# A change to a kernel

A Trainium2 kernel in raw Bass. Each change is traced through the code before it is run; then its result is given, and at the end why.

## The inputs

From the reference program:

~~~python
kernel_name = 'mk_prb_d1_jaxref_r8_6e9a6e'
~~~

The reference program's inputs, by name, type and shape:

~~~text
L0_attn_x: float32 [16, 256, 256]
L0_attn_wq: float32 [256, 256]
L0_attn_wk: float32 [256, 256]
L0_attn_wv: float32 [256, 256]
L0_attn_wo: float32 [256, 256]
L0_attn_fq1_w: float32 [16, 16]
L0_attn_fq1_b: float32 [16]
L0_attn_fq2_w: float32 [16, 16]
L0_attn_fq2_b: float32 [16]
L0_attn_fk1_w: float32 [16, 16]
L0_attn_fk1_b: float32 [16]
L0_attn_fk2_w: float32 [16, 16]
L0_attn_fk2_b: float32 [16]
L0_attn_norm_w: float32 [16]
L0_ffn_router_w: float32 [8, 256]
L0_ffn_gate_w: float32 [8, 512, 256]
L0_ffn_up_w: float32 [8, 512, 256]
L0_ffn_down_w: float32 [8, 256, 512]
~~~

## The kernel

This version passes the check below. Parts that the changes do not touch are left out, as marked.

~~~python
from contextlib import ExitStack
import concourse.bass as bass
from concourse import mybir
from concourse.alu_op_type import AluOpType as ALU
F32 = mybir.dt.float32
F32R = mybir.dt.float32r
BF16 = mybir.dt.bfloat16
I32 = mybir.dt.int32
U32 = mybir.dt.uint32
ACT = mybir.ActivationFunctionType
X_AXIS = mybir.AxisListType.X
P = 128
NT = 4096
D = 256
KC = D // P
BLK = 512
NBLK = NT // BLK
TT = BLK // P
DK = 16
HH = P // DK
PAIRS = HH // 2
NE = 8
# ... lines 23 to 27 left out
AUG = D + NE
FT = 256
SUB = FT // P
MAX_TILES = NT // FT
WE = KC * NI * 2 + IC * D
# ... lines 33 to 38 stand in the diff
        self.eng, self.sem, self.base, self.n = eng, sem, base, 0
    def link(self, ins):
# ... lines 41 to 47 stand in the diff
            return ctx.enter_context(nc.sbuf_tensor(name, shape, dt))
        def ps(name, shape, dt=F32):
            return ctx.enter_context(nc.psum_tensor(name, shape, dt))
# ... lines 51 to 56 left out
        ident = sb("ident", [P, P])
        head_mask = sb("head_mask", [P, HH, DK])
        head_mean = sb("head_mean", [P, P])
        causal = sb("causal", [P, P])
        before = sb("before", [P, P], BF16)
        ones_bf = sb("ones_bf", [P, P], BF16)
# ... lines 63 to 65 left out
        lower_e = sb("lower_e", [P, NE, NE])
        parity = sb("parity", [P, 2])
        parity_b = sb("parity_b", [P, 2])
        eps = sb("eps", [P, 1])
        bq2 = sb("bq2", [P, 1])
# ... lines 71 to 81 stand in the diff
        w_lo = [sb(f"w_lo{i}", [P, WE], F32R) for i in range(2)]
        base = sb("base", [P, TT + 1, NE])
        from_end = sb("from_end", [P, TT])
        tile_no = sb("tile_no", [P, TT])
        idx_acc = sb("idx_acc", [P, NE, 2, NT // P])
# ... lines 87 to 89 left out
        def sb1(name, shape, dt=F32):
            return ph1.enter_context(nc.sbuf_tensor(name, shape, dt))
# ... lines 92 to 98 left out
        ln_o = sb1("ln_o", [P, 2, BLK])
        slot_i = sb1("slot_i", [P, TT, NE], I32)
        lo_i = sb1("lo_i", [P, TT, NE], I32)
        xna = sb1("xna", [P, TT, AUG])
        xT_hi = sb1("xT_hi", [P, KC, BLK], F32R)
        xT_lo = sb1("xT_lo", [P, KC, BLK], F32R)
        t2q = sb1("t2q", [P, 2, BLK])
        t2k = sb1("t2k", [P, 2, 2, BLK])
        q = sb1("q", [P, 2, BLK])
        kz = sb1("kz", [P, 2, 2, BLK])
        kf = sb1("kf", [P, 2, 2, P])
# ... lines 110 to 116 stand in the diff
        on_hi = sb1("on_hi", [P, 2, BLK], F32R)
        on_lo = sb1("on_lo", [P, 2, BLK], F32R)
        xr = sb1("xr", [P, TT, D])
        yout = sb1("yout", [P, TT, D])
        lg = sb1("lg", [P, TT, NE])
# ... lines 122 to 130 left out
        sel = sb1("sel", [P, TT, NE], BF16)
# ... lines 132 to 135 left out
        oh_hi = sb1("oh_hi", [P, TT * NE, NT // P])
        oh_rhs = sb1("oh_rhs", [P, TT * NE, 2, NT // P], BF16)
# ... lines 138 to 146 left out
        gT_hi = sb2("gT_hi", [P, KC, FT], F32R)
        gT_lo = sb2("gT_lo", [P, KC, FT], F32R)
        sg = sb2("sg", [P, IC, FT])
        h = sb2("h", [P, IC, FT])
        h_hi = sb2("h_hi", [P, IC, FT], F32R)
# ... lines 152 to 162 stand in the diff
                 "gi_step gathered xg_free ghi_ok glo_ok gu_ps silu_ok h_free hhi_ok hlo_ok y_ps ya_ok yd_ok "
# ... lines 164 to 177 stand in the diff
        block = ctx.enter_context(nc.Block())
        @block.sync
# ... lines 180 to 188 stand in the diff
                if not last:
                    sp.wait_ge(xn_ok, s + 1)
                    sp.dma_start(xa[:, :, :], x_blk[s + 1]).then_inc(x_in, DMA)
                sp.wait_ge(o_free, 2 * s + 2)
                sp.dma_start(xr[:, :, :], x_blk[s]).then_inc(xr_in, DMA)
                sp.wait_ge(w_ok, s + 1)
                sp.dma_start(table_blk[s], xna[:, :, :]).then_inc(table_in, DMA)
                sp.wait_ge(y_ok, 2 * s + 2)
                sp.dma_start(out_blk[s], yout[:, :, :]).then_inc(yout_free, DMA)
# ... lines 198 to 200 left out
            for e in range(1, NE):
                sp.wait_ge(wsplit, PIECES * e)
                sp.dma_start(w_raw[:, :], wffn[e]).then_inc(w_in, DMA)
        @block.gpsimd
        def _(pool):
            g = nc.gpsimd
            g.memset(ident[:, :], 0.0).then_inc(pool_step, 1)
            g.memset(head_mask[:, :, :], 1.0).then_inc(pool_step, 1)
            g.memset(causal[:, :], 1.0).then_inc(pool_step, 1)
            g.memset(before[:, :], 1.0).then_inc(pool_step, 1)
            g.memset(lower_e[:, :, :], 1.0).then_inc(pool_step, 1)
            pool.wait_ge(pool_step, 5)
# ... lines 213 to 216 left out
            g.affine_select(out=causal[:, :], in_=causal[:, :], compare_op=ALU.is_ge, fill=0.0,
                            base=0, pattern=[[1, P]], channel_multiplier=-1).then_inc(pool_step, 1)
            g.affine_select(out=before[:, :], in_=before[:, :], compare_op=ALU.is_ge, fill=0.0,
                            base=-1, pattern=[[1, P]], channel_multiplier=-1).then_inc(pool_step, 1)
            g.affine_select(out=lower_e[:, :, :], in_=lower_e[:, :, :], compare_op=ALU.is_ge, fill=0.0,
                            base=-1, pattern=[[1, NE], [-1, NE]], channel_multiplier=0).then_inc(pool_step, 1)
            pool.wait_ge(pool_step, 10)
            g.affine_select(out=head_mask[:, :, :], in_=head_mask[:, :, :], compare_op=ALU.is_ge, fill=0.0,
                            base=DK - 1, pattern=[[DK, HH], [0, DK]], channel_multiplier=-1).then_inc(pool_step, 1)
            pool.wait_ge(pool_step, 11)
# ... lines 227 to 238 left out
            g.memset(vz[:, :, :, :, :], 0.0)
            g.memset(yout[:, :, :], 0.0).then_inc(yout_free, DMA)
            g.tensor_scalar(head_mean[:, :], head_mask[:, :, :].rearrange("p h d -> p (h d)"), 1.0 / DK, None,
# ... lines 242 to 254 stand in the diff
                for t in range(TT):
                    last = g.tensor_scalar(oh_rhs[:, t * NE:(t + 1) * NE, 1, :], oh_hi[:, t * NE:(t + 1) * NE, :],
                                           tile_no[:, t:t + 1], None, ALU.mult)
                last.then_inc(oh_ok, 1)
                pool.wait_ge(oh_ok, s + 1)
                pool.sem_inc(pool_gate, 1)
                chain.link(g.tensor_scalar(tile_no[:, :], tile_no[:, :], float(TT), None, ALU.add))
                for half in range(2):
# ... lines 263 to 272 stand in the diff
                wlo = w_lo[par][:, bass.ds(c0, PW)]
                link(g.tensor_copy(whi, raw))
                g.tensor_tensor(wlo, raw, whi.bitcast(F32), ALU.subtract).then_inc(wsplit, 1)
            step = pool.alloc_register("pool_steps")
            pool.reg_mov(step, b_reg)
            def link(ins):
                ins.then_inc(pool_step, 1)
                pool.wait_ge(pool_step, pool.snap(step) + 1)
                pool.reg_add(step, step, 1)
                pool.sem_inc(pool_gate, 1)
            pool.wait_ge(w_in, DMA)
# ... lines 284 to 286 left out
            pool.wait_ge(table_in, DMA * NBLK)
            pool.wait_ge(yout_free, DMA * (NBLK + 1))
# ... lines 289 to 322 left out
            with pool.Fori(0, NE // 2) as ep:
                for par in range(2):
# ... lines 325 to 343 left out
                    for piece in range(1, PIECES):
                        with pool.If(n + PIECES - pool.snap(pieces) < piece + 1):
                            pool.wait_ge(w_free, ep * 2 + (par + 1))
                            pool.wait_ge(w_in, (ep * 2 + (par + 2)) * DMA)
# ... lines 348 to 354 left out
            pool.wait_ge(scattered, (pool.snap(done) + 1) * (SUB * DMA))
        @block.scalar
        def _(act):
            a = nc.scalar
            for f in range(4):
                act.wait_ge(fused_ps, f + 1)
                a.activation(wqk_hi[:, f, :, :].rearrange("p c n -> p (c n)"), A[f][:, :], ACT.Copy).then_inc(setup_act, 1)
            def token_rstd(s):
                act.wait_ge(var_ok, s + 1)
                a.activation(ln_x[:, :], var_eps[:, :], ACT.Ln).then_inc(ln_x_ok, 1)
                act.wait_ge(ln_x_ok, s + 1)
# ... lines 366 to 411 stand in the diff
            done = act.alloc_register("act_tiles")
            act.reg_mov(done, 0)
            def tokens_hi(n):
                act.wait_ge(xg_free, n + 2)
                a.activation(gT_hi[:, :, :].rearrange("p c t -> p (c t)"), A[0][:, :], ACT.Copy).then_inc(ghi_ok, 1)
            tokens_hi(0)
            with act.Fori(0, NE // 2) as ep:
                for par in range(2):
                    n = act.value_load(n_tiles[0:1, bass.ds(ep * 2 + par, 1)], min_val=1, max_val=MAX_TILES)
                    with act.Fori(0, n):
                        t = act.snap(done, min_val=0, max_val=NE * MAX_TILES - 1)
                        for ic in range(IC):
# ... lines 424 to 426 left out
                            a.activation(h_hi[:, ic, :], h[:, ic, :], ACT.Copy).then_inc(hhi_ok, 1)
                        tokens_hi(t + 1)
                        act.wait_ge(y_ps, t * SUB + 1)
                        act.wait_ge(scattered, (t + 3) * (SUB * DMA))
                        a.activation(ybuf[:, 0, :], O[0][:, 0:D], ACT.Copy,
                                     scale=w_tok[:, bass.ds(t * (SUB * NE) + (ep * 2 + par), 1)]).then_inc(ya_ok, 1)
                        act.reg_add(done, done, 1)
        @block.vector
        def _(dve):
            v = nc.vector
            c0 = Chain(dve, setup_dve)
            dve.wait_ge(loads, 3 * DMA)
            dve.wait_ge(masks, 1)
            for f in range(4):
                v.tensor_tensor(feat[:, f, :].rearrange("p (h d) -> p h d", h=HH), head_mask[:, :, :],
                                smalls[:, f * DK:(f + 1) * DK].unsqueeze(1).to_broadcast([P, HH, DK]),
                                ALU.mult).then_inc(feat_ok, 1)
            for par in range(2):
                last = v.tensor_reduce(parity[:, par:par + 1], head_mask[:, par:HH:2, 0:1].rearrange("p h d -> p d h"),
                                       axis=X_AXIS, op=ALU.add)
            c0.link(last)
# ... lines 448 to 460 stand in the diff
                                       wqk_hi[:, f, :, :].rearrange("p c n -> p (c n)").bitcast(F32), ALU.subtract)
                last.then_inc(fused_ok, 1)
            v.memset(mx[:, :], 0.0).then_inc(o_free, 2)
            chain_reg = dve.alloc_register("dve_base")
            dve.reg_mov(chain_reg, 0)
            def norm_stats(s, chain):
                dve.wait_ge(x_in, DMA * s + DMA)
                for t in range(TT):
                    last = v.bn_stats(stats[:, t, :], xa[:, t, :])
                chain.link(last)
                dve.sem_inc(dve_gate, 1)
                for t in range(TT):
                    last = v.bn_aggr(mv[:, t, :], stats[:, t, :])
                chain.link(last)
                v.tensor_scalar(var_eps[:, :], mv[:, :, 1], LN_EPS, None, ALU.add).then_inc(var_ok, 1)
# ... lines 476 to 481 left out
            def norm_apply(s, first=False):
                if not first:
                    dve.wait_ge(table_in, DMA * s)
                    dve.wait_ge(xt_ps, KC * s)
                for t in range(TT):
                    last = v.tensor_scalar(xna[:, t, 0:D], xa[:, t, :], mv[:, t, 0:1], rstd_x[:, t:t + 1],
                                           ALU.subtract, ALU.mult)
                last.then_inc(xn_ok, 1)
# ... lines 490 to 499 stand in the diff
                v.tensor_tensor(ls[:, :, :], lg[:, :, :], mx[:, :].unsqueeze(2).to_broadcast([P, TT, NE]),
                                ALU.subtract).then_inc(ls_ok, 1)
            def softmax_tail(s, chain):
                dve.wait_ge(ex_ok, s + 1)
                chain.link(v.tensor_reduce(sm[:, :], ex[:, :, :], axis=X_AXIS, op=ALU.add))
# ... lines 505 to 516 left out
            def choose(s, chain):
                chain.link(v.tensor_reduce(cum[:, :, :], c_gt[:, :, :, :], axis=X_AXIS, op=ALU.add))
                chain.link(v.tensor_scalar(keep[:, :, :], cum[:, :, :], TOP_P, None, ALU.is_le))
                v.tensor_copy(sel[:, :, :], keep[:, :, :]).then_inc(sel_ok, 1)
                v.tensor_tensor(xna[:, :, D:AUG], pr[:, :, :], keep[:, :, :], ALU.mult).then_inc(w_ok, 1)
            def slots(s, chain):
# ... lines 523 to 526 left out
                v.tensor_tensor(slot[:, :, :], A[2][:, 0:TT * NE].rearrange("p (t e) -> p t e", t=TT),
                                base[:, 0:TT, :], ALU.add).then_inc(rank_ok, 1)
# ... lines 529 to 539 left out
                v.tensor_tensor(oh_hi[:, :, :], hi_iota[:, :].unsqueeze(1).to_broadcast([P, n, NT // P]),
                                hi.unsqueeze(2).to_broadcast([P, n, NT // P]), ALU.is_equal).then_inc(slot_ok, 1)
                v.tensor_scalar(from_end[:, :], from_end[:, :], float(-BLK), None, ALU.add)
                chain.link(v.tensor_copy(base[:, 0, :], base[:, TT, :]))
            def one_hot(s, t):
                ins = v.tensor_tensor(oh_lo[:, t * NE:(t + 1) * NE, :], lo_iota[:, :].unsqueeze(1).to_broadcast([P, NE, P]),
                                      slot_lo[:, t, :].unsqueeze(2).to_broadcast([P, NE, P]), ALU.is_equal)
                if t == TT - 1:
                    ins.then_inc(lo_ok, 1)
            def head_norm(s, half, chain):
                dve.wait_ge(ro_ok, 2 * s + half + 1)
# ... lines 551 to 593 stand in the diff
                v.tensor_tensor(idx_acc[:, :, :, :].rearrange("p e a n -> p (e a n)"),
                                A[3][:, :], idx_acc[:, :, :, :].rearrange("p e a n -> p (e a n)"),
# ... lines 596 to 609 stand in the diff
            chain = Chain(dve, dve_step, None)
            norm_stats(0, chain)
# ... lines 612 to 618 stand in the diff
            block_step(NBLK - 1, True)
            chain = Chain(dve, dve_step, dve.snap(chain_reg))
            dve.wait_ge(idx_ok, NBLK)
            dve.wait_ge(table_in, DMA * NBLK)
            dve.wait_ge(yout_free, DMA * (NBLK + 1))
# ... lines 624 to 637 left out
            def tokens_lo(n):
                dve.wait_ge(ghi_ok, n + 1)
                v.tensor_tensor(gT_lo[:, :, :].rearrange("p c t -> p (c t)"), A[0][:, :],
                                gT_hi[:, :, :].rearrange("p c t -> p (c t)").bitcast(F32), ALU.subtract).then_inc(glo_ok, 1)
# ... lines 642 to 644 left out
            with dve.Fori(0, NE // 2) as ep:
                for par in range(2):
                    n = dve.value_load(n_tiles[0:1, bass.ds(ep * 2 + par, 1)], min_val=1, max_val=MAX_TILES)
                    with dve.Fori(0, n):
                        t = dve.snap(done, min_val=0, max_val=NE * MAX_TILES - 1)
                        for ic in range(IC):
# ... lines 651 to 653 left out
                            v.tensor_tensor(h_lo[:, ic, :], h[:, ic, :], h_hi[:, ic, :].bitcast(F32),
                                            ALU.subtract).then_inc(hlo_ok, 1)
                        tokens_lo(t + 1)
                        dve.wait_ge(y_ps, t * SUB + 2)
                        dve.wait_ge(scattered, (t + 3) * (SUB * DMA))
                        v.tensor_scalar(ybuf[:, 1, :], O[1][:, 0:D],
                                        w_tok[:, bass.ds(t * (SUB * NE) + (NE + par) + ep * 2, 1)], None,
                                        ALU.mult).then_inc(yd_ok, 1)
                        dve.reg_add(done, done, 1)
        @block.tensor
        def _(pe):
            mm = nc.tensor.matmul
            def product(out_ap, l_hi, l_lo, r_hi, r_lo, n, k):
                mm(out_ap, l_hi, r_hi, start=(k == 0), stop=False)
                mm(out_ap, l_hi, r_lo, start=False, stop=False)
                return mm(out_ap, l_lo, r_hi, start=False, stop=(k == n - 1))
            pe.wait_ge(natural, DMA)
            for f in range(4):
                pe.wait_ge(feat_ok, f + 1)
                for kc in range(KC):
                    for hc in range(2):
                        last = mm(A[f][:, kc * D + hc * P:kc * D + hc * P + P], nat[:, f // 2, hc, kc * P:(kc + 1) * P],
                                  feat[:, f, :], start=True, stop=True)
                last.then_inc(fused_ps, 1)
# ... lines 678 to 706 stand in the diff
                    pe.wait_ge(qk_ok, 6 * s + 3 * half + 3)
                rows = slice(32 * g, 32 * g + 32)
                for t in range(2):
# ... lines 710 to 722 stand in the diff
                    tok = slice((2 * b + 1) * P, (2 * b + 2) * P)
                    mm(O[half][:, tok], kv[:, half, b, :], q[:, half, tok], start=True, stop=True, skip_group_check=True)
                pe.wait_ge(s_ok, NGROUP * s + i + 1)
                for t in range(2):
# ... lines 727 to 790 stand in the diff
                    for t in range(TT):
                        n = t * NE + e
# ... lines 793 to 811 stand in the diff
            pe.nop().then_inc(xg_free, 1)
            pe.nop().then_inc(w_free, 1)
            pe.wait_ge(tab_ok, 1)
            pe.wait_ge(o_free, 2 * NBLK + 2)
            done = pe.alloc_register("pe_tiles")
            pe.reg_mov(done, 0)
            def tokens(n):
                pe.wait_ge(gathered, n * (SUB * DMA) + SUB * DMA)
# ... lines 820 to 826 left out
            with pe.Fori(0, NE // 2) as ep:
                for par in range(2):
# ... lines 829 to 831 left out
                    with pe.Fori(0, n):
# ... lines 833 to 845 left out
                        for ic in range(IC):
                            pe.wait_ge(hlo_ok, t * IC + (ic + 1))
                            w = slice(down0 + ic * D, down0 + (ic + 1) * D)
                            for sub in range(SUB):
                                tok = slice(sub * P, (sub + 1) * P)
# ... lines 851 to 855 left out
                    pe.wait_ge(y_ps, pe.snap(done) * SUB)
                    pe.nop().then_inc(w_free, 1)
def kernel(**inputs):
# ... lines 859 to 862 left out
    by_row = lambda w: w.reshape(KC, P, -1).transpose(1, 0, 2)
    heads = lambda v: np.tile(v, (HH, 1))
    arrays = {
        "x": a["x"].reshape(NT, D),
# ... lines 867 to 874 stand in the diff
    }
    arrays = {n: np.ascontiguousarray(v) for n, v in arrays.items()}
    nc = bacc.Bacc("TRN2", target_bir_lowering=False, num_devices=1)
# ... lines 878 to 880 left out
    build(nc, out=out, **args)
    r = run_bass_kernel_spmd(nc, [arrays], core_ids=[0])
    return r.results[0]["out"].reshape(inputs["L0_attn_x"].shape)
~~~

## The check

Each version is built for the chip and then run in the instruction-level simulator with its race detector on. The run must end, and the outputs must be finite and agree with the reference within bounds. A version can fail by a data race, a semaphore race, a deadlock, NaN or inf, wrong values, a read of memory that it has not written, or a refusal by the build. The simulator fills memory that was never written with NaN and refuses most reads of bytes that still belong to an earlier tile.

## Change 1, to the kernel above

~~~diff
--- before.py
+++ after.py
@@ -33,6 +33,7 @@
 PIECES = 4
 PW = WE // PIECES
 NGROUP = 2 * 2 * PAIRS
+NS = 4
 DMA = 16
 class Chain:
     def __init__(self, eng, sem, base=None):
@@ -41,7 +42,7 @@
         ins.then_inc(self.sem, 1)
         self.n += 1
         self.eng.wait_ge(self.sem, self.n if self.base is None else self.base + self.n)
-def build(nc, x, wqk_nat, small, wvo, router, wffn, out):
+def build(nc, x, wqk_nat, small, wvr, wo, wffn, out):
     ctx = ExitStack()
     with ctx:
         def sb(name, shape, dt=F32):
@@ -71,11 +72,10 @@
         smalls = sb("smalls", [P, 4 * DK + 5])
         wqk_hi = sb("wqk_hi", [P, 4, KC, D], F32R)
         wqk_lo = sb("wqk_lo", [P, 4, KC, D], F32R)
-        wvo_hi = sb("wvo_hi", [P, 2, KC, D], F32R)
-        wvo_lo = sb("wvo_lo", [P, 2, KC, D], F32R)
-        rt_raw = sb("rt_raw", [P, KC, NE])
-        rt_hi = sb("rt_hi", [P, KC, NE], F32R)
-        rt_lo = sb("rt_lo", [P, KC, NE], F32R)
+        wvr_hi = sb("wvr_hi", [P, KC, AUG], F32R)
+        wvr_lo = sb("wvr_lo", [P, KC, AUG], F32R)
+        wo_hi = sb("wo_hi", [P, KC, D], F32R)
+        wo_lo = sb("wo_lo", [P, KC, D], F32R)
         feat = sb("feat", [P, 4, P])
         w_raw = sb("w_raw", [P, WE])
         w_hi = [sb(f"w_hi{i}", [P, WE], F32R) for i in range(2)]
@@ -110,7 +110,7 @@
         k_tok = sb1("k_tok", [P, 2, 2, P])
         kv = sb1("kv", [P, 2, 2, P])
         vz = sb1("vz", [P, TT, 2 * PAIRS, 4, DK])
-        s_sb = sb1("s_sb", [P, 2, 4, P])
+        s_sb = sb1("s_sb", [P, NS, 4, P])
         sq = sb1("sq", [P, 2, BLK])
         rstd_o = sb1("rstd_o", [P, 2, BLK])
         on = sb1("on", [P, 2, BLK])
@@ -152,11 +152,14 @@
         h_lo = sb2("h_lo", [P, IC, FT], F32R)
         ybuf = sb2("ybuf", [P, SUB, D])
         w_tok = sb2("w_tok", [P, (NE * MAX_TILES + 1) * SUB * NE])
-        A = [ps(f"A{i}", [P, 512]) for i in range(4)]
+        A_all = ps("A_all", [P, 4, 512])
+        A = [A_all[:, i, :] for i in range(4)]
         S = [ps(f"S{i}", [P, 512]) for i in range(2)]
+        scores_banks = S + A[0:2]
+        values_banks = [A[2], A[3], A[0], A[1]]
         O = [ps(f"O{i}", [P, 512]) for i in range(2)]
         names = ("loads natural masks feat_ok fused_ps fused_ok split_ok setup_dve setup_act "
-                 "x_in xn_ok xt_ps xhi_ok xlo_ok lg_ps lg_ok proj_ps t2_ok qk_ok v_ok kf_ok kt_ps kt_ok kv_ps kv_ok "
+                 "x_in xn_ok xt_ps xhi_ok xlo_ok lg_ok proj_ps t2_ok qk_ok v_ps v_ok kf_ok kt_ps kt_ok kv_ps kv_ok "
                  "s_ps s_ok pv_ps sq_ok ms_ps ro_ok var_ok rs0_ok ln_x_ok ln_o_ok on_ok onhi_ok onlo_ok wo_ps o_free xr_in yout_free y_ok "
                  "ls_ok ex_ok sel_ok rank_ps rank_ok slot_ok lo_ok oh_ok idx_ps idx_ok w_ok table_in "
                  "dve_step pool_step act_step tab_ok w_in wsplit w_free "
@@ -164,14 +167,15 @@
                  "wt_ok scattered pool_gate dve_gate pe_gate")
         sems = {n: sem(n) for n in names.split()}
         (loads, natural, masks, feat_ok, fused_ps, fused_ok, split_ok, setup_dve, setup_act,
-         x_in, xn_ok, xt_ps, xhi_ok, xlo_ok, lg_ps, lg_ok, proj_ps, t2_ok, qk_ok, v_ok, kf_ok, kt_ps, kt_ok, kv_ps, kv_ok,
+         x_in, xn_ok, xt_ps, xhi_ok, xlo_ok, lg_ok, proj_ps, t2_ok, qk_ok, v_ps, v_ok, kf_ok, kt_ps, kt_ok, kv_ps, kv_ok,
          s_ps, s_ok, pv_ps, sq_ok, ms_ps, ro_ok, var_ok, rs0_ok, ln_x_ok, ln_o_ok, on_ok, onhi_ok, onlo_ok, wo_ps, o_free, xr_in, yout_free, y_ok,
          ls_ok, ex_ok, sel_ok, rank_ps, rank_ok, slot_ok, lo_ok, oh_ok, idx_ps, idx_ok, w_ok, table_in,
          dve_step, pool_step, act_step, tab_ok, w_in, wsplit, w_free,
          gi_step, gathered, xg_free, ghi_ok, glo_ok, gu_ps, silu_ok, h_free, hhi_ok, hlo_ok, y_ps, ya_ok, yd_ok,
          wt_ok, scattered, pool_gate, dve_gate, pe_gate) = [sems[n] for n in names.split()]
         nat = w_raw[:, 0:2 * KC * D].rearrange("p (m c k) -> p m c k", m=2, c=KC)
-        vo_raw = w_raw[:, 2 * KC * D:4 * KC * D].rearrange("p (m c k) -> p m c k", m=2, c=KC)
+        wvr_raw = w_raw[:, 2 * KC * D:2 * KC * D + KC * AUG].rearrange("p (c k) -> p c k", c=KC)
+        wo_raw = w_raw[:, 2 * KC * D + KC * AUG:3 * KC * D + KC * AUG].rearrange("p (c k) -> p c k", c=KC)
         down0 = 2 * KC * NI
         def bank_gu(ic):
             return (A[1], A[2], A[3], S[0])[ic]
@@ -180,9 +184,9 @@
         def _(sp):
             sp.dma_start(xa[:, :, :], x_blk[0]).then_inc(x_in, DMA)
             sp.dma_start(smalls[:, :], small).then_inc(loads, DMA)
-            sp.dma_start(rt_raw[:, :, :], router).then_inc(loads, DMA)
             sp.dma_start(nat, wqk_nat).then_inc(natural, DMA)
-            sp.dma_start(vo_raw, wvo).then_inc(loads, DMA)
+            sp.dma_start(wvr_raw, wvr).then_inc(loads, DMA)
+            sp.dma_start(wo_raw, wo).then_inc(loads, DMA)
             sp.wait_ge(split_ok, 2)
             sp.dma_start(w_raw[:, :], wffn[0]).then_inc(w_in, DMA)
             def block_step(s, last):
@@ -242,13 +246,14 @@
                             ALU.mult).then_inc(masks, 1)
             b_reg = pool.alloc_register("pool_base")
             pool.reg_mov(b_reg, 11)
-            def block_step(s):
-                chain = Chain(pool, pool_step, pool.snap(b_reg))
+            def first_keys(s):
                 for half in range(2):
                     pool.wait_ge(qk_ok, 6 * s + 3 * half + 3)
                     first = [kz[:, half, par, :].rearrange("p (b c m) -> p b c m", b=2, c=2)[:, :, 0, :]
                              for par in range(2)]
                     g.tensor_tensor(kf[:, half, :, :], first[0], first[1], ALU.add).then_inc(kf_ok, 1)
+            def block_step(s, last):
+                chain = Chain(pool, pool_step, pool.snap(b_reg))
                 pool.wait_ge(slot_ok, s + 1)
                 pool.sem_inc(pool_gate, 1)
                 g.tensor_scalar(oh_rhs[:, :, 0, :], oh_hi[:, :, :], part[:, 0:1], None, ALU.mult)
@@ -263,10 +268,13 @@
                     pool.wait_ge(onhi_ok, 2 * s + half + 1)
                     g.tensor_tensor(on_lo[:, half, :], on[:, half, :], on_hi[:, half, :].bitcast(F32),
                                     ALU.subtract).then_inc(onlo_ok, 1)
+                if not last:
+                    first_keys(s + 1)
                 pool.reg_add(b_reg, b_reg, chain.n)
+            first_keys(0)
             with pool.Fori(0, NBLK - 1) as s:
-                block_step(s)
-            block_step(NBLK - 1)
+                block_step(s, False)
+            block_step(NBLK - 1, True)
             def split_piece(par, c0):
                 raw = w_raw[:, bass.ds(c0, PW)]
                 whi = w_hi[par][:, bass.ds(c0, PW)]
@@ -366,46 +374,51 @@
                 a.activation(rstd_x[:, :], ln_x[:, :], ACT.Exp, scale=-0.5).then_inc(rs0_ok, 1)
             def head_rstd(s, half):
                 act.wait_ge(ms_ps, 2 * s + half + 1)
-                a.activation(ln_o[:, half, :], (A[0] if half == 0 else A[2])[:, :], ACT.Ln, bias=eps[:, 0:1]).then_inc(ln_o_ok, 1)
+                a.activation(ln_o[:, half, :], A[3 - half][:, :], ACT.Ln, bias=eps[:, 0:1]).then_inc(ln_o_ok, 1)
                 act.wait_ge(ln_o_ok, 2 * s + half + 1)
                 a.activation(rstd_o[:, half, :], ln_o[:, half, :], ACT.Exp, scale=-0.5).then_inc(ro_ok, 1)
+            def heads_hi(s, half):
+                act.wait_ge(on_ok, 2 * s + half + 1)
+                a.activation(on_hi[:, half, :], on[:, half, :], ACT.Copy).then_inc(onhi_ok, 1)
             def front(s):
                 for c in range(KC):
                     act.wait_ge(xt_ps, KC * s + c + 1)
-                    a.activation(xT_hi[:, c, :], A[c][:, :], ACT.Copy).then_inc(xhi_ok, 1)
-            def block_step(s, last):
+                    a.activation(xT_hi[:, c, :], S[c][:, :], ACT.Copy).then_inc(xhi_ok, 1)
+            def second_maps(s):
                 for half in range(2):
-                    act.wait_ge(proj_ps, 6 * s + 2 * half + 1)
-                    if not last or True:
-                        a.activation(t2q[:, half, :], A[1][:, :], ACT.Identity, bias=bq2[:, 0:1],
-                                     scale=DK ** -0.5).then_inc(t2_ok, 1)
-                    act.wait_ge(proj_ps, 6 * s + 2 * half + 2)
+                    act.wait_ge(proj_ps, 4 * s + 2 * half + 1)
+                    a.activation(t2q[:, half, :], A[1][:, :], ACT.Identity, bias=bq2[:, 0:1],
+                                 scale=DK ** -0.5).then_inc(t2_ok, 1)
+                    act.wait_ge(proj_ps, 4 * s + 2 * half + 2)
                     for par in range(2):
                         a.activation(t2k[:, half, par, :], A[3][:, :], ACT.Identity, bias=parity_b[:, par:par + 1],
                                      scale=parity[:, par:par + 1]).then_inc(t2_ok, 1)
-                for i in range(2):
-                    act.wait_ge(proj_ps, 6 * s + 5 + i)
-                    for j in range(2):
-                        o = vz[:, 2 * i + j, :, 0:4:3, :]
-                        last_v = a.activation(o, A[i][:, j * D:(j + 1) * D].rearrange("p (g e d) -> p g e d", e=2, d=DK),
-                                              ACT.Copy)
-                    last_v.then_inc(v_ok, 1)
+            def block_step(s, last):
+                for t in range(TT):
+                    act.wait_ge(v_ps, TT * s + t + 1)
+                    a.activation(vz[:, t, :, 0:4:3, :], values_banks[t][:, 0:D].rearrange("p (g e d) -> p g e d", e=2, d=DK),
+                                 ACT.Copy).then_inc(v_ok, 1)
                 act.wait_ge(kt_ps, s + 1)
                 a.activation(k_tok[:, :, :, :].rearrange("p a b m -> p (a b m)"), A[2][:, :], ACT.Copy).then_inc(kt_ok, 1)
                 act.wait_ge(ls_ok, s + 1)
                 a.activation(ex[:, :, :], ls[:, :, :], ACT.Exp).then_inc(ex_ok, 1)
-                for half in range(2):
-                    act.wait_ge(pv_ps, NGROUP * s + NGROUP // 2 * (half + 1))
-                    a.activation(sq[:, half, :], O[half][:, :], ACT.Square).then_inc(sq_ok, 1)
-                    if half == 1 and not last:
-                        front(s + 1)
-                    head_rstd(s, half)
-                    act.wait_ge(on_ok, 2 * s + half + 1)
-                    a.activation(on_hi[:, half, :], on[:, half, :], ACT.Copy).then_inc(onhi_ok, 1)
-                    if half == 0 and not last:
-                        token_rstd(s + 1)
+                if not last:
+                    token_rstd(s + 1)
+                act.wait_ge(pv_ps, NGROUP * s + NGROUP // 2)
+                a.activation(sq[:, 0, :], O[0][:, :], ACT.Square).then_inc(sq_ok, 1)
+                head_rstd(s, 0)
+                heads_hi(s, 0)
+                if not last:
+                    front(s + 1)
+                act.wait_ge(pv_ps, NGROUP * s + NGROUP)
+                a.activation(sq[:, 1, :], O[1][:, :], ACT.Square).then_inc(sq_ok, 1)
+                head_rstd(s, 1)
+                heads_hi(s, 1)
+                if not last:
+                    second_maps(s + 1)
             token_rstd(0)
             front(0)
+            second_maps(0)
             with act.Fori(0, NBLK - 1) as s:
                 block_step(s, False)
             block_step(NBLK - 1, True)
@@ -448,13 +461,13 @@
             v.tensor_scalar(parity_b[:, :], parity[:, :], smalls[:, 4 * DK + 3:4 * DK + 4], None, ALU.mult)
             v.tensor_scalar(bq2[:, :], smalls[:, 4 * DK + 1:4 * DK + 2], DK ** -0.5, None, ALU.mult)
             for c in range(KC):
-                last = v.tensor_scalar(vo_raw[:, 1, c, :], vo_raw[:, 1, c, :], smalls[:, 4 * DK + 4:4 * DK + 5], None,
+                last = v.tensor_scalar(wo_raw[:, c, :], wo_raw[:, c, :], smalls[:, 4 * DK + 4:4 * DK + 5], None,
                                        ALU.mult)
             c0.link(last)
-            v.tensor_copy(wvo_hi[:, :, :, :], vo_raw)
-            c0.link(v.tensor_copy(rt_hi[:, :, :], rt_raw[:, :, :]))
-            v.tensor_tensor(wvo_lo[:, :, :, :], vo_raw, wvo_hi[:, :, :, :].bitcast(F32), ALU.subtract).then_inc(split_ok, 1)
-            v.tensor_tensor(rt_lo[:, :, :], rt_raw[:, :, :], rt_hi[:, :, :].bitcast(F32), ALU.subtract)
+            v.tensor_copy(wvr_hi[:, :, :], wvr_raw)
+            c0.link(v.tensor_copy(wo_hi[:, :, :], wo_raw))
+            v.tensor_tensor(wvr_lo[:, :, :], wvr_raw, wvr_hi[:, :, :].bitcast(F32), ALU.subtract)
+            v.tensor_tensor(wo_lo[:, :, :], wo_raw, wo_hi[:, :, :].bitcast(F32), ALU.subtract).then_inc(split_ok, 1)
             for f in range(4):
                 dve.wait_ge(setup_act, f + 1)
                 last = v.tensor_tensor(wqk_lo[:, f, :, :].rearrange("p c n -> p (c n)"), A[f][:, :],
@@ -490,10 +503,25 @@
             def front_tail(s):
                 for c in range(KC):
                     dve.wait_ge(xhi_ok, KC * s + c + 1)
-                    v.tensor_tensor(xT_lo[:, c, :], A[c][:, :], xT_hi[:, c, :].bitcast(F32), ALU.subtract).then_inc(xlo_ok, 1)
-            def logits_copy(s, chain):
-                dve.wait_ge(lg_ps, s + 1)
-                v.tensor_copy(lg[:, :, :].rearrange("p t e -> p (t e)"), A[3][:, 0:TT * NE]).then_inc(lg_ok, 1)
+                    v.tensor_tensor(xT_lo[:, c, :], S[c][:, :], xT_hi[:, c, :].bitcast(F32), ALU.subtract).then_inc(xlo_ok, 1)
+            def logits_out(s):
+                dve.wait_ge(v_ok, TT * s + 2)
+                v.tensor_copy(lg[:, 0:2, :], A_all[:, 2:4, D:AUG])
+                dve.wait_ge(v_ok, TT * s + 4)
+                v.tensor_copy(lg[:, 2:4, :], A_all[:, 0:2, D:AUG]).then_inc(lg_ok, 1)
+            def queries_keys(s):
+                for half in range(2):
+                    dve.wait_ge(t2_ok, 6 * s + 3 * half + 1)
+                    v.scalar_tensor_tensor(q[:, half, :], A[0][:, :], smalls[:, 4 * DK:4 * DK + 1], t2q[:, half, :],
+                                           ALU.add, ALU.mult).then_inc(qk_ok, 1)
+                    for par in range(2):
+                        dve.wait_ge(t2_ok, 6 * s + 3 * half + 2 + par)
+                        v.scalar_tensor_tensor(kz[:, half, par, :], A[2][:, :], smalls[:, 4 * DK + 2:4 * DK + 3],
+                                               t2k[:, half, par, :], ALU.add, ALU.mult).then_inc(qk_ok, 1)
+            def masked_scores(s, i):
+                dve.wait_ge(s_ps, NGROUP * s + i + 1)
+                v.tensor_tensor(s_sb[:, i % NS, :, :], scores_banks[i % NS][:, :].rearrange("p (n c) -> p n c", n=4),
+                                causal[:, :].unsqueeze(1).to_broadcast([P, 4, P]), ALU.mult).then_inc(s_ok, 1)
             def softmax_head(s, chain):
                 dve.wait_ge(lg_ok, s + 1)
                 chain.link(v.tensor_reduce(mx[:, :], lg[:, :, :], axis=X_AXIS, op=ALU.max))
@@ -551,43 +579,35 @@
                 v.tensor_tensor(on[:, half, :], O[half][:, :], rstd_o[:, half, :], ALU.mult).then_inc(on_ok, 1)
             def block_step(s, last):
                 chain = Chain(dve, dve_step, dve.snap(chain_reg))
-                for half in range(2):
-                    dve.wait_ge(t2_ok, 6 * s + 3 * half + 1)
-                    v.scalar_tensor_tensor(q[:, half, :], A[0][:, :], smalls[:, 4 * DK:4 * DK + 1], t2q[:, half, :],
-                                           ALU.add, ALU.mult).then_inc(qk_ok, 1)
-                    for par in range(2):
-                        dve.wait_ge(t2_ok, 6 * s + 3 * half + 2 + par)
-                        v.scalar_tensor_tensor(kz[:, half, par, :], A[2][:, :], smalls[:, 4 * DK + 2:4 * DK + 3],
-                                               t2k[:, half, par, :], ALU.add, ALU.mult).then_inc(qk_ok, 1)
-                dve.wait_ge(kv_ps, s + 1)
-                v.tensor_tensor(kv[:, :, :, :].rearrange("p a b m -> p (a b) m"),
-                                A[3][:, :].rearrange("p (n m) -> p n m", n=4),
-                                head_mask[:, :, :].rearrange("p h d -> p (h d)").unsqueeze(1).to_broadcast([P, 4, P]),
-                                ALU.mult).then_inc(kv_ok, 1)
+                logits_out(s)
                 for i in range(NGROUP):
-                    dve.wait_ge(s_ps, NGROUP * s + i + 1)
-                    v.tensor_tensor(s_sb[:, i % 2, :, :], S[i % 2][:, :].rearrange("p (n c) -> p n c", n=4),
-                                    causal[:, :].unsqueeze(1).to_broadcast([P, 4, P]), ALU.mult).then_inc(s_ok, 1)
+                    masked_scores(s, i)
                     if i == 1:
+                        dve.wait_ge(kv_ps, s + 1)
+                        v.tensor_tensor(kv[:, :, :, :].rearrange("p a b m -> p (a b) m"),
+                                        A[3][:, :].rearrange("p (n m) -> p n m", n=4),
+                                        head_mask[:, :, :].rearrange("p h d -> p (h d)").unsqueeze(1).to_broadcast([P, 4, P]),
+                                        ALU.mult).then_inc(kv_ok, 1)
+                    if i == 2:
                         softmax_head(s, chain)
-                    if i == 2:
+                    if i == 3:
                         softmax_tail(s, chain)
-                    if i == 3:
+                    if i == 4:
                         ranked_before(chain)
-                    if i == 4:
+                    if i == 5:
                         choose(s, chain)
-                    if i == 5:
+                    if i == 6 and not last:
+                        norm_stats(s + 1, chain)
+                    if i == 7:
                         slots(s, chain)
-                    if 6 <= i < 6 + TT:
-                        one_hot(s, i - 6)
-                    if i == 10:
-                        head_norm(s, 0, chain)
-                    if i == 11 and not last:
-                        norm_stats(s + 1, chain)
-                    if i == 12 and not last:
+                    if i == 8 and not last:
                         norm_refine(s + 1, chain)
+                    if 9 <= i < 9 + TT:
+                        one_hot(s, i - 9)
                     if i == 13 and not last:
                         norm_apply(s + 1)
+                    if i == 14:
+                        head_norm(s, 0, chain)
                 if not last:
                     front_tail(s + 1)
                 dve.wait_ge(idx_ps, s + 1)
@@ -596,14 +616,13 @@
                                 ALU.add).then_inc(idx_ok, 1)
                 head_norm(s, 1, chain)
                 if not last:
-                    logits_copy(s + 1, chain)
+                    queries_keys(s + 1)
                 dve.wait_ge(xr_in, DMA * s + DMA)
                 dve.wait_ge(yout_free, DMA * s + DMA)
                 for i in range(2):
                     dve.wait_ge(wo_ps, 2 * s + i + 1)
-                    o = v.tensor_tensor(yout[:, 2 * i:2 * i + 2, :], O[i][:, :].rearrange("p (t d) -> p t d", t=2),
-                                        xr[:, 2 * i:2 * i + 2, :], ALU.add)
-                    o.then_inc(y_ok, 1)
+                    v.tensor_tensor(yout[:, 2 * i:2 * i + 2, :], O[i][:, :].rearrange("p (t d) -> p t d", t=2),
+                                    xr[:, 2 * i:2 * i + 2, :], ALU.add).then_inc(y_ok, 1)
                 chain.link(v.memset(stats[:, 0, 0:1], 0.0))
                 v.memset(stats[:, 0, 1:2], 0.0).then_inc(o_free, 2)
                 dve.reg_add(chain_reg, chain_reg, chain.n)
@@ -612,7 +631,7 @@
             norm_refine(0, chain)
             norm_apply(0, True)
             front_tail(0)
-            logits_copy(0, chain)
+            queries_keys(0)
             dve.reg_mov(chain_reg, chain.n)
             with dve.Fori(0, NBLK - 1) as s:
                 block_step(s, False)
@@ -678,29 +697,30 @@
             pe.wait_ge(fused_ps, 4)
             pe.nop().then_inc(split_ok, 1)
             pe.wait_ge(fused_ok, 4)
-            def transposes(s, first=False):
+            def transposes(s, c):
                 pe.wait_ge(xn_ok, s + 1)
-                if not first:
-                    pe.wait_ge(on_ok, 2 * s - 1)
-                for c in range(KC):
-                    for t in range(TT):
-                        last = nc.tensor.transpose(A[c][:, t * P:(t + 1) * P], xna[:, t, c * P:(c + 1) * P], ident[:, :])
-                    last.then_inc(xt_ps, 1)
-            def logits(s, first=False):
-                pe.wait_ge(xlo_ok, KC * s + KC)
-                if not first:
-                    pe.wait_ge(idx_ok, s)
                 for t in range(TT):
-                    for c in range(KC):
-                        tok = slice(t * P, (t + 1) * P)
-                        last = product(A[3][:, t * NE:(t + 1) * NE], xT_hi[:, c, tok], xT_lo[:, c, tok],
-                                       rt_hi[:, c, :], rt_lo[:, c, :], KC, c)
-                last.then_inc(lg_ps, 1)
+                    last = nc.tensor.transpose(S[c][:, t * P:(t + 1) * P], xna[:, t, c * P:(c + 1) * P], ident[:, :])
+                last.then_inc(xt_ps, 1)
             def project(bank, f, half):
                 w = slice(half * P, (half + 1) * P)
                 for c in range(KC):
                     last = product(bank[:, :], wqk_hi[:, f, c, w], wqk_lo[:, f, c, w], xT_hi[:, c, :], xT_lo[:, c, :], KC, c)
                 return last
+            def projections(s, first=False):
+                pe.wait_ge(xlo_ok, KC * s + KC)
+                for half in range(2):
+                    if half == 1:
+                        pe.wait_ge(qk_ok, 6 * s + 1)
+                    project(A[0], 0, half)
+                    project(A[1], 1, half).then_inc(proj_ps, 1)
+                    if half == 1:
+                        pe.wait_ge(qk_ok, 6 * s + 3)
+                    elif not first:
+                        pe.wait_ge(ln_o_ok, 2 * s)
+                        pe.wait_ge(idx_ok, s)
+                    project(A[2], 2, half)
+                    project(A[3], 3, half).then_inc(proj_ps, 1)
             def scores(s, i):
                 half, b, g = i // 8, i // 4 % 2, i % 4
                 if i % 8 == 0:
@@ -710,13 +730,12 @@
                     tok = slice((2 * b + t) * P, (2 * b + t + 1) * P)
                     for par in range(2):
                         n = 2 * t + par
-                        last = mm(S[i % 2][:, n * P:(n + 1) * P], kz[rows, half, par, tok], q[rows, half, tok],
+                        last = mm(scores_banks[i % NS][:, n * P:(n + 1) * P], kz[rows, half, par, tok], q[rows, half, tok],
                                   start=True, stop=True, tile_position=(32 * g, 0))
                 last.then_inc(s_ps, 1)
             def values(s, i):
                 half, b, g = i // 8, i // 4 % 2, i % 4
                 if i == 0:
-                    pe.wait_ge(v_ok, 2 * s + 2)
                     pe.wait_ge(kv_ok, s + 1)
                     pe.wait_ge(o_free, 2 * s + 2)
                 if i % 4 == 0:
@@ -727,64 +746,16 @@
                     tok = slice((2 * b + t) * P, (2 * b + t + 1) * P)
                     for par in range(2):
                         w = vz[:, 2 * b + t, half * PAIRS + g, 2 * par:2 * par + 2, :].rearrange("p a d -> p (a d)")
-                        last = mm(O[half][32 * g:32 * g + 32, tok], w, s_sb[:, i % 2, 2 * t + par, :],
+                        last = mm(O[half][32 * g:32 * g + 32, tok], w, s_sb[:, i % NS, 2 * t + par, :],
                                   start=False, stop=True, skip_group_check=True, tile_position=(0, 32 * g))
                 last.then_inc(pv_ps, 1)
             def mean_squares(s, half):
                 pe.wait_ge(sq_ok, 2 * s + half + 1)
                 if half == 1:
                     pe.wait_ge(rank_ok, s + 1)
-                mm((A[0] if half == 0 else A[2])[:, :], head_mean[:, :], sq[:, half, :], start=True,
-                   stop=True).then_inc(ms_ps, 1)
-            def block_step(s, last):
-                pe.wait_ge(lg_ok, s + 1)
-                for half in range(2):
-                    if half == 1:
-                        pe.wait_ge(qk_ok, 6 * s + 1)
-                    project(A[0], 0, half)
-                    project(A[1], 1, half).then_inc(proj_ps, 1)
-                    if half == 1:
-                        pe.wait_ge(qk_ok, 6 * s + 3)
-                    project(A[2], 2, half)
-                    project(A[3], 3, half).then_inc(proj_ps, 1)
-                pe.wait_ge(qk_ok, 6 * s + 4)
-                for t in range(TT):
-                    tok = slice(t * P, (t + 1) * P)
-                    for c in range(KC):
-                        o = product(A[t // 2][:, t % 2 * D:(t % 2 + 1) * D], xT_hi[:, c, tok], xT_lo[:, c, tok],
-                                    wvo_hi[:, 0, c, :], wvo_lo[:, 0, c, :], KC, c)
-                    if t % 2:
-                        o.then_inc(proj_ps, 1)
-                pe.wait_ge(kf_ok, 2 * s + 2)
-                pe.wait_ge(qk_ok, 6 * s + 6)
-                for half in range(2):
-                    for b in range(2):
-                        o = nc.tensor.transpose(A[2][:, (2 * half + b) * P:(2 * half + b + 1) * P], kf[:, half, b, :],
-                                                ident[:, :])
-                o.then_inc(kt_ps, 1)
-                scores(s, 0)
-                scores(s, 1)
-                pe.wait_ge(kt_ok, s + 1)
-                pe.wait_ge(v_ok, 2 * s + 2)
-                for half in range(2):
-                    for b in range(2):
-                        rhs = vz[:, 2 * b, half * PAIRS:(half + 1) * PAIRS, 0:4:3, :]
-                        o = mm(A[3][:, (2 * half + b) * P:(2 * half + b + 1) * P], k_tok[:, half, b, :], rhs,
-                               start=True, stop=True)
-                o.then_inc(kv_ps, 1)
-                for i in range(NGROUP):
-                    values(s, i)
-                    if i + 2 < NGROUP:
-                        scores(s, i + 2)
-                    if i == 5:
-                        pe.wait_ge(sel_ok, s + 1)
-                        chosen = sel[:, :, :].rearrange("p t e -> p (t e)")
-                        mm(A[2][:, 0:TT * NE], before[:, :], chosen, start=True, stop=True)
-                        mm(A[2][:, TT * NE:2 * TT * NE], ones_bf[:, :], chosen, start=True, stop=True).then_inc(rank_ps, 1)
-                    if i == 8:
-                        mean_squares(s, 0)
-                if not last:
-                    transposes(s + 1)
+                mm(A[3 - half][:, :], head_mean[:, :], sq[:, half, :], start=True, stop=True).then_inc(ms_ps, 1)
+            def slot_tokens(s):
+                pe.wait_ge(ln_o_ok, 2 * s + 1)
                 pe.wait_ge(oh_ok, s + 1)
                 pe.wait_ge(lo_ok, s + 1)
                 for e in range(NE):
@@ -793,19 +764,64 @@
                         o = mm(A[3][:, e * 64:(e + 1) * 64], oh_lo[:, n, :],
                                oh_rhs[:, n, :, :].rearrange("p a n -> p (a n)"), start=(t == 0), stop=(t == TT - 1))
                 o.then_inc(idx_ps, 1)
-                mean_squares(s, 1)
-                if not last:
-                    logits(s + 1)
+            def output_projection(s):
                 pe.wait_ge(onlo_ok, 2 * s + 2)
                 for t in range(TT):
                     tok = slice(t * P, (t + 1) * P)
                     for half in range(2):
                         o = product(O[t // 2][:, t % 2 * D:(t % 2 + 1) * D], on_hi[:, half, tok], on_lo[:, half, tok],
-                                    wvo_hi[:, 1, half, :], wvo_lo[:, 1, half, :], 2, half)
+                                    wo_hi[:, half, :], wo_lo[:, half, :], 2, half)
                     if t % 2:
                         o.then_inc(wo_ps, 1)
-            transposes(0, True)
-            logits(0, True)
+            def block_step(s, last):
+                for t in range(TT):
+                    tok = slice(t * P, (t + 1) * P)
+                    if t == 0:
+                        pe.wait_ge(qk_ok, 6 * s + 6)
+                    for c in range(KC):
+                        o = product(values_banks[t][:, 0:AUG], xT_hi[:, c, tok], xT_lo[:, c, tok],
+                                    wvr_hi[:, c, :], wvr_lo[:, c, :], KC, c)
+                    o.then_inc(v_ps, 1)
+                scores(s, 0)
+                pe.wait_ge(kf_ok, 2 * s + 2)
+                pe.wait_ge(v_ok, TT * s + TT)
+                pe.wait_ge(lg_ok, s + 1)
+                for half in range(2):
+                    for b in range(2):
+                        o = nc.tensor.transpose(A[2][:, (2 * half + b) * P:(2 * half + b + 1) * P], kf[:, half, b, :],
+                                                ident[:, :])
+                o.then_inc(kt_ps, 1)
+                scores(s, 1)
+                scores(s, 2)
+                pe.wait_ge(kt_ok, s + 1)
+                for half in range(2):
+                    for b in range(2):
+                        rhs = vz[:, 2 * b, half * PAIRS:(half + 1) * PAIRS, 0:4:3, :]
+                        o = mm(A[3][:, (2 * half + b) * P:(2 * half + b + 1) * P], k_tok[:, half, b, :], rhs,
+                               start=True, stop=True)
+                o.then_inc(kv_ps, 1)
+                scores(s, 3)
+                for i in range(NGROUP):
+                    values(s, i)
+                    if i + NS < NGROUP:
+                        scores(s, i + NS)
+                    if i == 3:
+                        pe.wait_ge(sel_ok, s + 1)
+                        chosen = sel[:, :, :].rearrange("p t e -> p (t e)")
+                        mm(A[2][:, 0:TT * NE], before[:, :], chosen, start=True, stop=True)
+                        mm(A[2][:, TT * NE:2 * TT * NE], ones_bf[:, :], chosen, start=True, stop=True).then_inc(rank_ps, 1)
+                    if i == 9:
+                        mean_squares(s, 0)
+                    if 12 <= i < 12 + KC and not last:
+                        transposes(s + 1, i - 12)
+                slot_tokens(s)
+                mean_squares(s, 1)
+                if not last:
+                    projections(s + 1)
+                output_projection(s)
+            for c in range(KC):
+                transposes(0, c)
+            projections(0, True)
             with pe.Fori(0, NBLK - 1) as s:
                 block_step(s, False)
             block_step(NBLK - 1, True)
@@ -867,8 +883,8 @@
         "wqk_nat": np.stack([by_row(a["wq"]), by_row(a["wk"])], 1),
         "small": np.concatenate([heads(a[n].T) for n in ("fq1_w", "fq2_w", "fk1_w", "fk2_w")]
                                 + [heads(a[n][:, None]) for n in ("fq1_b", "fq2_b", "fk1_b", "fk2_b", "norm_w")], 1),
-        "wvo": np.stack([by_row(a["wv"].T), by_row(a["wo"].T)], 1),
-        "router": by_row(a["router_w"].T),
+        "wvr": by_row(np.concatenate([a["wv"].T, a["router_w"].T], 1)),
+        "wo": by_row(a["wo"].T),
         "wffn": np.concatenate([
             w.transpose(0, 2, 1).reshape(NE, -1, P, w.shape[1]).transpose(0, 2, 1, 3).reshape(NE, P, -1)
             for w in (a["gate_w"], a["up_w"], a["down_w"])], 2),
~~~

### Trace

1. Hunks in order.
- `NS = 4`: ring depth for scores. The `build` signature takes `wvr, wo` in place of `router, wvo`.
- SBUF: `wvo_*` and `rt_*` go; `wvr_hi/lo [P,2,264]` and `wo_hi/lo [P,2,256]` come; `s_sb` has 4 slots.
- PSUM: `A_all [P,4,512]` with `A[i]` as views; `scores_banks` = S0,S1,A0,A1; `values_banks` = A2,A3,A0,A1.
- Semaphores: `lg_ps` is dropped, `v_ps` added. SP loads `wvr_raw` and `wo_raw`.
- Pool: `first_keys(s+1)` moves to the end of the block.
- ACT: transposes are read from S, `head_rstd` reads `A[3 - half]`, `second_maps(s+1)` is early, and values are copied per token tile.
- DVE: `logits_out`, `queries_keys`, `masked_scores`, new slots for the side work.
- PE: per-bank transposes, `projections(s+1)` ahead of `output_projection(s)`, router columns inside the value matmul.
- Host: arrays `wvr`, `wo`.

2. Weights. `by_row` of a [256,264] array gives [128,2,264], the shape of `wvr_raw`. Its words are 1024..1551 of `w_raw`, and `wo_raw` is 1552..2063. `IC` is hidden, but four `bank_gu` banks suggest 4, so `WE` is about 3072 and all of it fits. `loads` gets three increments (small, wvr, wo), matching `3 * DMA`. The scaling of `wo_raw` is linked before the copy; `wo_hi` is linked after `wvr_hi`. `wvr_lo` has no increment of its own, but `wo_lo` behind it on DVE raises `split_ok`, and PE also waits `fused_ok, 4`, which comes later on DVE. Every reader is ordered.

3. Space. PSUM: 4+2+2 = 8 banks, as before. SBUF: weights were 8192+8192+192 bytes and are now 4224+4096. Is that right? `wvo_hi` is 2*2*256*4 = 4096 bytes, so the pair is 8192, plus 192 for the router: 8384 against 8320. `s_sb` adds 4096, so growth is 4032 bytes. An estimate from printed shapes is about 94 KB persistent plus about 113 KB in phase 1, with some 5 KB of small hidden tiles: about 212,000 against about 212,800 bytes. Several declarations are left out, so the total cannot be closed. It appears to fit, with little room.

4. Values and logits, block s. PE waits `qk_ok, 6*s + 6`, then writes A2,A3,A0,A1, columns 0..263, each inside one 2 KiB bank. DVE raised that count only after `t2_ok` up to 6s+6, so ACT's reads of A1 and A3 are finished too. ACT copies columns 0..255 with `v_ok` 4s+1..4s+4. DVE reads `A_all[:, 2:4, D:AUG]` after 4s+2: t=0 is A2 and t=1 is A3, rows 0,1 of `lg`. After 4s+4 it reads A0,A1 for t=2,3. ACT has left each pair before DVE enters it, so no bank meets two readers. A DVE read over more than one PSUM bank is allowed by the Trainium skill, Advanced Engine Details and Errata. `softmax_head` waits `lg_ok`.

5. Can the next PE writes hit unread logits? `scores(s,0)` goes to S0, whose transpose was read by `xT_lo`; PE passed `xlo_ok` in `projections`. The `kf` transpose into A2 follows `v_ok, TT*s+TT` and `lg_ok, s+1`. `scores(s,2)` in A0, the `kv` product in A3 and `scores(s,3)` in A1 follow the same waits. The `v_ok` wait removed from `values` is covered by these.

6. Score ring. i=0..3 are primed. `values(i)` waits `s_ok` 16s+i+1, then `scores(i+4)` reuses the same bank. DVE writes `s_sb[:, i % NS]` after `s_ps` for i, which PE issued behind `values(i-4)`. Middle: scores(9) is emitted at i=5 into S1, after `s_ok` for 5. Last: scores(15) at i=11. Row group g equals i%4, so one scores bank always sees one row tile.

7. Transposes at i=12,13. S0's last score is 12, and `values(12)` waited for its mask; S1's is 13, likewise. PE at i=12 waits `xn_ok` s+2. DVE gives it at i=13, needing scores(13), already emitted at i=9. `norm_apply(s+1)` waits table_in 16(s+1); SP needs `w_ok` s+1, given at DVE i=5, and `o_free` 2s+2, given before the block. No cycle.

8. Other cross waits. PE at i=3 waits `sel_ok`; DVE gives it at i=5, needing scores(5), emitted at i=1. DVE i=7 waits `rank_ps` with scores(7) emitted just ahead. DVE i=1 waits `kv_ps`: PE needs `kt_ok`, ACT gives it after the value copies, and PE needs only scores 0..2 before it. ACT in `token_rstd(s+1)` waits `var_ok`, from DVE i=6; DVE needs from ACT before that `v_ok` and `ex_ok`, which ACT already gave. DVE i=8 then gets `rs0_ok`. PE i=9 waits `sq_ok` 2s+1: ACT needs `pv_ps` 16s+8, given at i=7. DVE i=14 waits `ro_ok`, which follows from that.

9. Tail. ACT passes `heads_hi(s,0)` after DVE i=14, then `front(s+1)`. DVE `front_tail` gets `xhi_ok`. PE `slot_tokens` needs `oh_ok` (Pool, off `slot_ok`) and `lo_ok` (i=12). ACT squares O1, PE forms A2, DVE does `head_norm(s,1)` after idx. ACT copies `on_hi`, then `second_maps(s+1)`; DVE enters `queries_keys(s+1)`. PE is in `projections(s+1)`, needing `ln_o_ok` 2s+2 and `idx_ok` s+1, both given. Pool gives `onlo_ok` 2s+2 before `first_keys(s+1)`, so `output_projection` cannot be held by it. The chain runs through.

10. Bank reuse there. A3: kv is read before `kv_ok`; mean squares 0 at i=9; `slot_tokens` waits `ln_o_ok, 2*s + 1`; `projections` waits `idx_ok`. A2: k transpose until `kt_ok`, ranks until `rank_ok`, mean squares 1 until `ln_o_ok` 2s+2. A0,A1: last scores 14,15, masked before `values(15)`. O banks: `onlo_ok` implies `onhi_ok`, which implies `on_ok`, which follows both readers. `A[3 - half]` agrees on PE and ACT.

11. Early SBUF writes. `queries_keys(s+1)` overwrites `q` and `kz`: DVE waited `t2_ok`, behind `proj_ps`, behind all scores and values of s on PE, and PE had passed `kf_ok`. `kf` (s+1) follows `qk_ok`, hence the old transposes. `t2q` and `t2k` follow `proj_ps`, issued after `qk_ok` 6s+6. `xT_hi` follows `xt_ps`, later on PE than the value products; the Trainium skill, TensorE, says matmuls complete in program order. `xna` is guarded by `table_in` and `xt_ps`.

12. Counts and edges. `proj_ps` is 4 per block, `t2_ok` and `qk_ok` 6, `v_ps` and `v_ok` 4, `kf_ok` 2. `first_keys(0)` precedes the loop and 7 more follow: 16 in all. The last block skips all s+1 work on every engine consistently. `chain.n` is counted while tracing, so the register sums stay right. For phase 2, PE waits `o_free, 2 * NBLK + 2`, DVE and Pool the last `yout_free`; those cover the new bank users.

13. Weighing. No missing order, cycle or wrong index was found. The riskiest new access is the logits read of banks shared with value copies and soon reused; `v_ok` before it and `lg_ok, s + 1` after it close it. The remaining doubt is the SBUF total and the hidden lines. The forecast is a pass.

Verdict before the run: it passes the check (chance of passing: 85 in 100).

### Result

The version deadlocked.

~~~text
DeadlockException: Deadlock detected!
simulate(): machine quiescent with 8 timeline(s) still parked — deadlock:
  The program has branches, so an instruction said to be still to come may never run.
  Core 0: PE is stuck at I-3009 (FusedRegOps, just before kernel.py:791): kf_ok (Sem120) is 2 and must be >= 4. Everything found on this core that adds to it has run; PL I-146 (TensorTensor, kernel.py:254) is the last in program order.
  Core 0: DVE is stuck at I-1204 (TensorTensor, kernel.py:523): s_ps (Sem125) is 17 and must be >= 18. PE I-1976 (Matmult, kernel.py:733) adds 1 on each pass of its loop, and PE is stuck in that loop at I-3009; 31 more instructions would add to it.
  Core 0: PL is stuck at I-157 (EventSemaphore, just before kernel.py:259): slot_ok (Sem148) is 1 and must be >= 2. DVE I-1347 (TensorTensor, kernel.py:568) adds 1 on each pass of its loop, and DVE is stuck in that loop at I-1204; 1 more instruction would add to it.
  Core 0: SP is stuck at I-2906 (FusedRegOps, just before kernel.py:199): w_ok (Sem153) is 1 and must be >= 2. DVE I-1270 (TensorTensor, kernel.py:549) adds 1 on each pass of its loop, and DVE is stuck in that loop at I-1204; 1 more instruction would add to it.
  Core 0: ACT is stuck at I-837 (Activation, kernel.py:402): kt_ps (Sem121) is 1 and must be >= 2. PE I-1993 (Matmult, kernel.py:791) adds 1 on each pass of its loop, and PE is stuck in that loop at I-3009; 1 more instruction would add to it.
~~~

## Trying a fix

PE, in block 1, waits for `kf_ok` 4 but finds 2, and the message says that everything adding to it has run: only `first_keys(0)` was built. In Pool's `block_step(s, last)`, the loop over `t` binds `last = g.tensor_scalar(...)`. The parameter `False` is thereby replaced by an instruction object, which is true, so `if not last: first_keys(s + 1)` emits nothing in any block. The diff's new use of `last` sets this off; before, Pool's function had no such parameter. PE then never issues `scores(1, 1)`: DVE waits for `s_ps` 18 at 17, ACT for `kt_ps`, Pool for `slot_ok`, SP for `w_ok`. A repair has to keep the flag intact, so the loop's local needs another name. The other printed `block_step` bodies do not rebind it.

~~~diff
--- before.py
+++ after.py
@@ -259,7 +259,7 @@
                 g.tensor_scalar(oh_rhs[:, :, 0, :], oh_hi[:, :, :], part[:, 0:1], None, ALU.mult)
                 for t in range(TT):
-                    last = g.tensor_scalar(oh_rhs[:, t * NE:(t + 1) * NE, 1, :], oh_hi[:, t * NE:(t + 1) * NE, :],
+                    tail = g.tensor_scalar(oh_rhs[:, t * NE:(t + 1) * NE, 1, :], oh_hi[:, t * NE:(t + 1) * NE, :],
                                            tile_no[:, t:t + 1], None, ALU.mult)
-                last.then_inc(oh_ok, 1)
+                tail.then_inc(oh_ok, 1)
                 pool.wait_ge(oh_ok, s + 1)
                 pool.sem_inc(pool_gate, 1)
~~~

With `last` intact, the loop body emits `first_keys(s + 1)`, giving 2 increments in each of 7 passes after the first 2, 16 in all. Pool reaches it after both `onlo_ok` increments, and DVE gives the `qk_ok` counts without needing Pool again, so no cycle appears. No storage or other count changes. The remaining risk is a race or wrong value in block 1 or later, which the deadlock kept from running; the printed waits appear to cover those accesses. Chance of passing: 87 in 100.

The patched version passed the check.

The pass confirms that the reuse of the name `last` was the whole obstacle: the loop body now holds `first_keys(s + 1)`, and no race or wrong value appeared in the later blocks; the patched version was not run on a chip. The patch cures the fault. It adds no wait and gives up nothing of the change, and no other printed `block_step` rebinds its flag.

## Why change 1 failed

The deciding rule is Python name rebinding, read from the code: an ordinary object is true, and the test runs while the program is built. Before the change Pool's `block_step(s)` made its keys unconditionally at its head, so reusing `last` was harmless. A chip would hang too (not run): the Trainium skill, Debugging Trainium Hangs, lists unsatisfiable waits as a cause.

The trace in hindsight. Step 12 failed: "`first_keys(0)` precedes the loop and 7 more follow: 16 in all". That counts calls the source seems to make, not calls the build emits. The value of `last` at `if not last:` was assumed to be the argument, without reading the unchanged lines between, which were printed. Step 12's sentence that the last block skips all s+1 work on every engine is true, but Pool skips it in every other block as well, so its "`kf_ok` 2" per block is false. Its count of 16 holds only for the patched version.

Step 9 took `first_keys(s+1)` as issued and concluded "The chain runs through". Step 11's "PE had passed `kf_ok`" is true only for block 0, and its "`kf` (s+1) follows `qk_ok`" speaks of a write that the build never emits. Step 8 said that before `kv_ps` PE needs `kt_ok` and only scores 0..2; it left out `pe.wait_ge(kf_ok, 2 * s + 2)`, the wait at which PE stops. Step 1 listed the move of `first_keys` but left out the new parameter. Step 13's "No missing order, cycle or wrong index" missed that the fault is a missing increment.

To carry over. When a change gives a builder function a new flag parameter, search the body, unchanged lines included, for an assignment to that name that runs before a test of the flag, then count the increments the built program really holds against each wait.
